# A change to a kernel

A Trainium2 kernel in raw Bass. Each change is traced through the code before it is run; then its result is given, and at the end why.

## The inputs

From the reference program:

~~~python
kernel_name = 'mk_conv_preact_d2_conv_nchw192_r2_2d288c'
~~~

The reference program's inputs, by name, type and shape:

~~~text
x: float32 [8, 96, 96, 96]
L0_conv_w_h: float32 [96, 1, 1, 7]
L0_conv_w_v: float32 [96, 1, 7, 1]
L0_conv_w_d45: float32 [96, 1, 7, 7]
L0_conv_w_d135: float32 [96, 1, 7, 7]
L0_conv_w_att1: float32 [48, 384]
L0_conv_w_att2: float32 [384, 48]
L0_conv_w_proj: float32 [96, 96, 3, 3]
L1_conv_temperature: float32 [1, 4, 1, 1]
L1_conv_w_qkv: float32 [288, 96]
L1_conv_w_proj: float32 [96, 96]
L1_conv_w_kv: float32 [192, 96]
L1_conv_w_q1: float32 [96, 96]
L1_conv_w_q2: float32 [96, 96]
L1_conv_w_kvconv: float32 [192, 1, 3, 3]
L1_conv_w_projf: float32 [96, 96]
~~~

## The kernel

This version passes the check below. Parts that the changes do not touch are left out, as marked.

~~~python
from contextlib import ExitStack
import concourse.bass as bass
from concourse import mybir
F32 = mybir.dt.float32
F32R = mybir.dt.float32r
ALU = mybir.AluOpType
ACT = mybir.ActivationFunctionType
AX = mybir.AxisListType
B, C, H, W = 8, 96, 96, 96
N = H * W
HEADS, HD = 4, 24
MID = 48
DIRS, KT = 4, 7
PAD = KT // 2
CR = 16
NCH = H // CR
XR, XP = CR + 2 * PAD, W + 2 * PAD
GR = 8
NG = H // GR
TR = 4
EP = W + 1
EN = (H + 2) * EP + 2
NV = W // 2 + 1
BANK = 512
SLOTS = 5
RES = 3
STATS = N // BANK
XSTAT = CR * W // BANK
U_MAX = 2 * STATS
U_ROWS = H // TR
U_DFT = C // 4 + C // 8
U_KV = H // 2
U_E = H // TR
AT_ROWS = U_MAX
AT_DFT1 = AT_ROWS + U_ROWS
AT_KV = AT_DFT1 + U_DFT
AT_DFT2 = AT_KV + U_KV
AT_E = AT_DFT2 + U_DFT
USES = AT_E + U_E
DFT_ORDER = []
for _j in range(C // 8 + 1):
    if _j < C // 8:
        DFT_ORDER += [(1, 2 * _j), (1, 2 * _j + 1)]
    if _j >= 1:
        DFT_ORDER.append((2, _j - 1))
assert len(DFT_ORDER) == U_DFT
CENTRE_FIRST = (4, 0, 1, 2, 3, 5, 6, 7, 8)
CENTRE_LAST = CENTRE_FIRST[::-1]
PADS = 6
TAPS = DIRS * (KT - 1)
UNITS = 2 * NCH
LEAD = 8
LEAD_TAPS = 6
MAX_TAPS = 4
UNIT_USES, UNIT_1 = 19, AT_DFT1 + 8
assert UNIT_1 + (LEAD - 3) * UNIT_USES + 16 < AT_E
GN_AT = 8
SUMS_AFTER = (0, 1, 1, 2, 1, 1)
HID_AT = 9
EDGES = 2
XN = STATS
ETILES = 3
VROWS, BEHIND = 4, 3
L0_SMALL, L1_SMALL, GN_SMALL = 8, 21, 7
def unit(u):
    return u // 2, NCH - 1 - u // 2, (u % 2 * 2, u % 2 * 2 + 1)
def first_image(b):
    return isinstance(b, int) and b == 0
def taps_before(b):
    return 0 if first_image(b) else b * (NCH * TAPS) - NCH * (KT - 1)
def unit_taps(b, u, k, parity):
    if first_image(b) and u % 2:
        return taps_before(b) + u // 2 * (TAPS - (KT - 1)) + TAPS // 2 + k
    per_turn = TAPS - (KT - 1) if first_image(b) else TAPS
    return taps_before(b) + u // 2 * per_turn + u % 2 * (TAPS // 2) + 2 * (k - 1) + parity + 1
def firsts_before(b, q):
    return q * (DIRS - 1) if first_image(b) else b * (DIRS * NCH) - NCH + q * DIRS
def tap_shift(d, k):
    s = k - PAD
    return [(0, s), (s, 0), (s, s), (s, -s)][d]
def build(nc, a, out):
    with ExitStack() as ctx:
        def sb(name, shape, dt=F32):
            return ctx.enter_context(nc.sbuf_tensor(name, shape, dt))
        def sem(name):
            return ctx.enter_context(nc.semaphore(name))
        EBYTES = -(-EN * 4 // 32) * 32
        arena = sb("arena", [128, 2 * EBYTES // 4])
        lo0 = nc.sbuf_base - 2 * EBYTES
        e_hi = nc.alloc_sbuf_tensor_at("e_hi", [C, EN], F32R, offset=lo0)
        e_lo = nc.alloc_sbuf_tensor_at("e_lo", [C, EN], F32R, offset=lo0 + EBYTES)
        z = nc.alloc_sbuf_tensor_at("z", [W, H, C], F32, offset=lo0)
        t_sp = nc.alloc_sbuf_tensor_at("t_sp", [H, NV, 2 * C], F32, offset=lo0 + H * C * 4)
        assert (H * C + NV * 2 * C) * 4 <= 2 * EBYTES
        SBYTES = CR * W * 4
        arena2 = sb("arena2", [128, SBYTES // 4])
        s0 = nc.sbuf_base - SBYTES
        s1 = nc.alloc_sbuf_tensor_at("s1", [H, 2, 8, W], F32, offset=s0)
        a32 = nc.alloc_sbuf_tensor_at("a32", [C, 9, C], F32, offset=s0)
        acc = nc.alloc_sbuf_tensor_at("acc", [C, CR, W], F32, offset=s0)
        x1 = sb("x1", [C + 1, N])
        xin = sb("xin", [C, 2, XR, XP])
        feat = sb("feat", [C, DIRS, CR * W])
# ... lines 104 to 117 left out
        att1, att2 = sb("att1", [C, DIRS, MID]), sb("att2", [MID, DIRS * C])
        xstats, x1stats = sb("xstats", [C, STATS, 6]), sb("x1stats", [C, 2 * NG, 6])
        mv, gstat, gpar = sb("mv", [C, 2]), sb("gstat", [C, 2]), sb("gpar", [C, 4])
        xpar, x1par = sb("xpar", [C, 2]), sb("x1par", [C, 2])
# ... lines 122 to 133 left out
        banks = ctx.enter_context(nc.psum_tensor("banks", [128, 8, BANK], F32))
# ... lines 135 to 137 left out
        feats_d = nc.dram_tensor("feats_d", (DIRS, C, N), F32, kind="Internal").ap()
# ... lines 139 to 174 left out
        def wait(eng, s, value):
            if not isinstance(value, int) or value > 0:
                eng.wait_ge(s, value)
        def apart(eng):
            eng.sem_inc(waits_passed[eng.engine], 1)
        def rows(buf, r0, n, dx=0):
            at = (r0 + 1) * EP + 1 + dx
            return buf[:, at:at + n * EP].rearrange("p (r c) -> p r c", c=EP)[:, :, 0:W]
        def small_chain(eng, s, total, i):
            state = [0]
            def step(ins):
                state[0] += 1
                assert state[0] <= total
                ins.then_inc(s, 1)
                eng.wait_ge(s, i * total + state[0])
            return step
        def stat_slot(n):
            return (n + NCH) % DIRS
        nstat = [len([n for n in range(NCH) if stat_slot(n) == s]) for s in range(DIRS)]
        per_slot = [nstat[s] + NCH - 1 for s in range(DIRS)]
        def stat_loaded(b, n):
            s = stat_slot(n)
            return feat_loaded[s], (b * per_slot[s] + n // DIRS + 1) * 16
        def summed(ch, k):
            return (ch + k) % DIRS
        def slot_free(b, ch, k):
            return (b * NCH + ch - 1) * DIRS + min(k + 2, DIRS)
        def combo_loaded(b, ch, d):
            return feat_loaded[d], (b * per_slot[d] + nstat[d] + ch) * 16
        def res_loads(b, j):
            return res_loaded[j % RES], (b * (NG // RES) + j // RES + 1) * 16
        def image(t, i):
            return t[i] if isinstance(i, int) else t[bass.ds(i, 1)].rearrange("a c n -> (a c) n")
        def steps(eng, start, step):
            start(0)
            step(0, True, False, True)
            with eng.Fori(1, B - 1) as b:
                step(b, True, True, True)
            step(B - 1, True, True, False)
            step(B, False, True, False)
        @block.sync
        def _(sp):
# ... lines 217 to 221 left out
            def load_xin(b, q):
                ch = NCH - 1 - q
                lo, hi = max(0, ch * CR - PAD), min(H, ch * CR + CR + PAD)
                at = lo - (ch * CR - PAD)
                x = image(a["x"], b)
                if q >= 2:
                    wait(sp, tap_done, unit_taps(b, 2 * q - 3, KT - 1, 0 if first_image(b) else 1))
                else:
                    last_turn = TAPS - (KT - 1) if isinstance(b, int) and b == 1 else TAPS
                    wait(sp, tap_done, 0 if first_image(b) else taps_before(b) + (q - 1) * last_turn)
                if first_image(b) and q >= 2:
                    sp.wait_ge(last_dir_sums, 2 * (q - 1))
                apart(sp)
                if isinstance(b, int) and b == 1:
                    sp.wait_ge(last_dir_sums, 2 * NCH)
                if isinstance(b, int) and b == 0 and q < 2:
                    sp.wait_ge(zeroed, 1)
                sp.dma_start(xin[:, q % 2, at:at + hi - lo, PAD:PAD + W],
                             x[:, lo * W:hi * W].rearrange("c (r w) -> c r w", w=W)).then_inc(xin_loaded[q % 2], 16)
            def start(b):
                x = image(a["x"], b)
                for n in range(NCH):
                    s = stat_slot(n)
                    if n < DIRS:
                        wait(sp, combo, slot_free(b, 0, n))
                    else:
                        wait(sp, x_stat, b * STATS + (n - DIRS + 1) * XSTAT)
                    sp.dma_start(feat[:, s], x[:, n * CR * W:(n + 1) * CR * W]).then_inc(feat_loaded[s], 16)
                    if first_image(b) and n == 1:
                        for dst, src in loads:
                            sp.dma_start(dst, src).then_inc(w_loaded, 16)
                load_xin(b, 0)
                load_xin(b, 1)
            def step(b, first, second, more):
                if not first:
                    return
                for u in range(UNITS - 2):
                    q, ch, dirs = unit(u)
                    for d in dirs:
                        if first_image(b) and d == DIRS - 1:
                            sp.wait_ge(last_dir_made, 2 * (q + 1))
                        else:
                            wait(sp, tap_done, unit_taps(b, u, KT - 1, d % 2))
                        sp.dma_start(feats_d[d, :, ch * CR * W:(ch + 1) * CR * W], feat[:, d]).then_inc(feat_stored[d], 16)
                    if u % 2 and q + 2 < NCH:
                        load_xin(b, q + 2)
                for ch in range(1, NCH):
                    for k in range(DIRS):
                        d = summed(ch, k)
                        if ch == 1:
                            wait(sp, feat_stored[d], (b + 1) * (NCH - 1) * 16)
                            apart(sp)
                        wait(sp, combo, slot_free(b, ch, k))
                        sp.dma_start(feat[:, d], feats_d[d, :, ch * CR * W:(ch + 1) * CR * W]).then_inc(feat_loaded[d], 16)
                if more:
                    start(b + 1)
            steps(sp, start, step)
        @block.gpsimd
        def _(pool):
            def gn_pow(chain, per, i, at, col, done):
                wait(pool, chain, i * per + at)
                pool.tensor_tensor(gpar[:, col:col + 1], gpar[:, col:col + 1], consts[:, 0:1], ALU.pow).then_inc(done, 1)
            def zero_pads():
                for e in (e_hi, e_lo):
                    f = e[:, :].bitcast(F32)
                    pool.memset(f[:, 0:EP], 0.0).then_inc(pads_zero, 1)
                    pool.memset(f[:, (H + 1) * EP:EN], 0.0).then_inc(pads_zero, 1)
                    pool.memset(f[:, EP:EP + H * EP].rearrange("p (r c) -> p r c", c=EP)[:, :, 0:1], 0.0)\
                        .then_inc(pads_zero, 1)
            def start(b):
                gn_pow(gnx_small, GN_SMALL, b, 5, 0, gnx_pow)
            def step(b, first, second, more):
                if second:
                    i = b - 1
                    pool.wait_ge(gram_done, i + 1)
                    apart(pool)
                    zero_pads()
                    pool.wait_ge(l1_small, i * L1_SMALL + 5)
                    pool.tensor_tensor(l1v[:, 1:2], l1v[:, 0:1], consts[:, 1:2], ALU.pow).then_inc(l1_pow, 1)
                    o = image(out, i)
                    for j in range(NG):
                        pool.wait_ge(fin_copied, i * NG + j + 1)
                        if j == 0:
                            apart(pool)
                            pool.wait_ge(x1_stored, (i + 1) * NG * 16)
                        apart(pool)
                        pool.dma_start(o[:, j * GR * W:(j + 1) * GR * W], res[:, j % RES], accum_op=ALU.add)\
                            .then_inc(out_stored[j % RES], 16)
                if first:
                    if not second:
                        zero_pads()
                    x, o = image(a["x"], b), image(out, b)
                    for j in range(NG + 1):
                        if j < NG:
                            if j < RES:
                                wait(pool, out_stored[j], b * (NG // RES) * 16)
                            else:
                                wait(pool, x1_done, b * NG + j - RES + 1)
                            apart(pool)
                            pool.dma_start(res[:, j % RES], x[:, j * GR * W:(j + 1) * GR * W])\
                                .then_inc(res_loaded[j % RES], 16)
                        if j >= 1:
                            pool.wait_ge(x1_done, b * NG + j)
                            apart(pool)
                            pool.dma_start(o[:, (j - 1) * GR * W:j * GR * W], x1[0:C, (j - 1) * GR * W:j * GR * W])\
                                .then_inc(x1_stored, 16)
                        if more and j == GN_AT:
                            start(b + 1)
                    gn_pow(gnx1_small, GN_SMALL, b, 5, 2, gnx1_pow)
# ... lines 331 to 338 left out
            for s in range(RES):
                pool.wait_ge(out_stored[s], B * (NG // RES) * 16)
        @block.scalar
        def _(act):
            wp32 = a32
            beside = [None]
            first_w = [wh[:, 0:1], wv[:, 0:1], w45[:, 0:1], w135[:, KT - 1:KT]]
            act.wait_ge(w_loaded, 24 * 16)
# ... lines 347 to 352 left out
            def norm_chunk(b, q):
                ch = NCH - 1 - q
                lo, hi = max(0, ch * CR - PAD), min(H, ch * CR + CR + PAD)
                at = lo - (ch * CR - PAD)
                if q == 0:
                    act.wait_ge(gnx_small, b * GN_SMALL + GN_SMALL)
                act.wait_ge(xin_loaded[q % 2], (b * (NCH // 2) + q // 2 + 1) * 16)
                v = xin[:, q % 2, at:at + hi - lo, PAD:PAD + W]
                act.activation(v, v, ACT.Identity, scale=xpar[:, 0:1], bias=xpar[:, 1:2]).then_inc(xin_ready, 1)
            def first_tap(b, u, d):
                q, ch, dirs = unit(u)
                d = dirs[d]
                dy, dx = tap_shift(d, 0)
                by_pe = first_image(b) and d == DIRS - 1
                act.wait_ge(xin_ready, b * NCH + q + 1)
                if q == NCH - 1:
                    act.wait_ge(edge_zero, (b + 1) * EDGES)
                if q >= 1:
                    act.wait_ge(squared, b * DIRS * NCH + (q - 1) * DIRS + d + 1)
                    act.wait_ge(feat_stored[d], (b * (NCH - 1) + q) * 16)
                if by_pe:
                    for half in range(2):
                        act.wait_ge(last_dir_sums, 2 * q + half + 1)
                        act.activation(feat[:, d].rearrange("p (s h n) -> p s h n", s=2, h=2)[:, half],
                                       conv_ps[0:C, half, :, 0:TR * W], ACT.Identity).then_inc(last_dir_made, 1)
                    return
                act.activation(feat[:, d].rearrange("p (r c) -> p r c", c=W),
                               xin[:, q % 2, PAD + dy:PAD + dy + CR, PAD + dx:PAD + dx + W],
                               ACT.Identity, scale=first_w[d]).then_inc(tap_first, 1)
            def square(b, u, d):
                q, ch, dirs = unit(u)
                d = dirs[d]
                if first_image(b) and d == DIRS - 1:
                    act.wait_ge(last_dir_made, 2 * (q + 1))
                else:
                    act.wait_ge(tap_done, unit_taps(b, u, KT - 1, d % 2))
                wait(act, squared, b * DIRS * NCH + q * DIRS + d)
                act.activation(sqjunk[:], feat[:, d], ACT.Square, accum_out=sq[:, d, ch:ch + 1]).then_inc(squared, 1)
            def unit_work(b, u, part=None):
                work = [(square, u, 0), (square, u, 1)]
                if u in (2, 4, 6, 8):
                    work.append((norm_chunk, u // 2 + 1))
                if u + 2 < UNITS:
                    work += [(first_tap, u + 2, 0), (first_tap, u + 2, 1)]
                for f, *args in work if part is None else work[part:part + 1]:
                    f(b, *args)
            def stage(i, u):
                n, after = divmod(u - UNIT_1, UNIT_USES)
                if beside[0] is not None and 0 <= n < LEAD - 2 and after % 4 == 0:
                    unit_work(beside[0], n + 1, after // 4)
                act.wait_ge(stage_full, i * USES + u + 1)
                return stage_ps[:, u % SLOTS]
            def max_row(i):
                act.wait_ge(l1_ps, i * 5 + 1)
                act.activation(wkv[C:C + 1, 0:C], small_ps[0:1, 0:C], ACT.Identity).then_inc(maxrow_ready, 1)
            def u_rows(i):
                for g in range(U_ROWS):
                    ps = stage(i, AT_ROWS + g)
                    act.activation(z[:, g * TR:(g + 1) * TR, :], ps[0:W, 0:TR * C].rearrange("p (r c) -> p r c", c=C),
                                   ACT.Identity).then_inc(stage_evac, 1)
            def dft(i, at, ch0, func):
                for n, (kind, g) in enumerate(DFT_ORDER):
                    ps = stage(i, at + n)
                    if kind == 1:
                        act.activation(s1[:, (g // 2) % 2, (g % 2) * 4:(g % 2) * 4 + 4, :],
                                       ps[0:H, 0:4 * W].rearrange("p (c v) -> p c v", v=W), ACT.Identity).then_inc(stage_evac, 1)
                    else:
                        act.activation(t_sp[:, :, ch0 + 8 * g:ch0 + 8 * g + 8].rearrange("p v c -> p c v"),
                                       ps[0:H, 0:8 * NV].rearrange("p (c v) -> p c v", v=NV), func).then_inc(stage_evac, 1)
            def kv_rows(i):
                for g in range(U_KV):
                    ps = stage(i, AT_KV + g)[0:W, 0:4 * C].rearrange("p (r c) -> p r c", c=2 * C)
                    act.activation(z[:, 2 * g:2 * g + 2, :], ps[:, :, 0:C], ACT.Exp)
                    act.activation(vrow[:, g % VROWS], ps[:, :, C:2 * C], ACT.Identity).then_inc(stage_evac, 1)
            def e_tiles(i, t0, t1):
                for t in range(t0, t1):
                    ps = stage(i, AT_E + t)
                    if t == 0:
                        act.wait_ge(pads_zero, (i + 2) * PADS)
                    if t >= ETILES:
                        act.wait_ge(e_ready, i * U_E + t - ETILES + 1)
                    act.activation(etile[:, t % ETILES], ps[0:C, 0:TR * W], ACT.Exp, bias=nmax[:, 1:2],
                                   accum_out=zq[:, t:t + 1]).then_inc(stage_evac, 1)
            def final_copy(i, j):
                act.wait_ge(fin_ready, i * NG + j + 1)
                if j >= RES:
                    act.wait_ge(out_stored[j % RES], (i * (NG // RES) + j // RES) * 16)
                act.activation(res[:, j % RES].rearrange("p (h n) -> p h n", h=2), conv_ps[0:C, j % 2, :, 0:TR * W],
                               ACT.Identity).then_inc(fin_copied, 1)
            def attn_exp(i):
                act.wait_ge(l1_small, i * L1_SMALL + 13)
                act.activation(junk[:], gram0[:, 0:C], ACT.Exp, bias=l1v[:, 5:6], accum_out=l1v[:, 6:7]).then_inc(l1_exp, 1)
            def a_split(i):
                act.wait_ge(l1_small, i * L1_SMALL + 20)
                act.activation(a_hi[:], a32[:], ACT.Identity).then_inc(a_hi_ready, 1)
            def att_softmax(b):
                act.wait_ge(l0_small, b * L0_SMALL + 6)
                act.activation(l0v[:, 12:16], l0v[:, 4:8], ACT.Exp, bias=l0v[:, 16:17], accum_out=l0v[:, 17:18]).then_inc(l0_exp, 1)
            def fg_high(b, ch):
                act.wait_ge(combo, (b * NCH + ch + 1) * DIRS)
                act.activation(rows(e_hi, ch * CR, CR), acc[:], ACT.Identity).then_inc(fg_hi, 1)
            def xn(b):
                act.wait_ge(gnx1_small, b * GN_SMALL + GN_SMALL)
                act.wait_ge(x1_stored, (b + 1) * NG * 16)
                for p in range(XN):
                    v = x1[0:C, p * (N // XN):(p + 1) * (N // XN)]
                    act.activation(v, v, ACT.Identity, scale=x1par[:, 0:1], bias=x1par[:, 1:2]).then_inc(xn_ready, 1)
            def start(b):
                norm_chunk(b, 0)
                norm_chunk(b, 1)
                for u in range(2):
                    first_tap(b, u, 0)
                    first_tap(b, u, 1)
            def step(b, first, second, more):
                i = b - 1
                beside[0] = b if first and second else None
                if first:
                    unit_work(b, 0)
                    if not second:
                        for u in range(1, LEAD - 1):
                            unit_work(b, u)
                if second:
                    u_rows(i)
                    max_row(i)
                    dft(i, AT_DFT1, 0, ACT.Gelu)
                    kv_rows(i)
                    dft(i, AT_DFT2, C, ACT.Identity)
                    e_tiles(i, 0, 9)
                    attn_exp(i)
                    e_tiles(i, 9, U_E)
                    a_split(i)
                def copies(j0, j1):
                    if second:
                        for j in range(j0, j1):
                            final_copy(i, j)
                if first:
                    unit_work(b, LEAD - 1)
                copies(0, 2)
                if first:
                    unit_work(b, 8)
                copies(2, 5)
                if first:
                    unit_work(b, 9)
                copies(5, 7)
                if first:
                    unit_work(b, 10)
                copies(7, 9)
                if first:
                    unit_work(b, 11)
                copies(9, HID_AT + 1)
                if first:
                    att_softmax(b)
                copies(HID_AT + 1, HID_AT + 2)
                if first:
                    fg_high(b, 0)
                copies(HID_AT + 2, NG)
                if first:
                    for ch in range(1, NCH):
                        fg_high(b, ch)
                    if more:
                        start(b + 1)
                    xn(b)
            steps(act, start, step)
        @block.vector
        def _(dve):
            taps_w = [lambda k: wh[:, k:k + 1], lambda k: wv[:, k:k + 1],
                      lambda k: w45[:, k * KT + k:k * KT + k + 1],
                      lambda k: w135[:, k * KT + KT - 1 - k:k * KT + KT - k]]
            def set_up():
                dve.wait_ge(w_loaded, 24 * 16)
                dve.wait_ge(zeroed, 1)
                dve.wait_ge(consts_set, 5)
                dve.wait_ge(wp_hi_ready, 1)
                dve.tensor_tensor(wp_lo[:], a32[:], wp_hi[:].bitcast(F32), ALU.subtract).then_inc(wp_ready, 1)
            def x_stats(b, n0, n1):
                for n in range(n0, n1):
                    ch, k = n // XSTAT, n % XSTAT
                    if k == 0:
                        s, v = stat_loaded(b, ch)
                        dve.wait_ge(s, v)
                    dve.bn_stats(xstats[:, n, :], feat[:, stat_slot(ch), k * BANK:(k + 1) * BANK]).then_inc(x_stat, 1)
            def group_norm(b, stats, chain, ps_sem, pow_sem, col, par, last_stat, last_count):
                st = small_chain(dve, chain, GN_SMALL, b)
                dve.wait_ge(last_stat, last_count)
                apart(dve)
                st(dve.bn_aggr(mv[:], stats[:]))
                st(dve.scalar_tensor_tensor(out=mv[:, 1:2], in0=mv[:, 0:1], scalar=mv[:, 0:1], in1=mv[:, 1:2],
                                            op0=ALU.mult, op1=ALU.add))
                dve.wait_ge(ps_sem, b + 1)
                st(dve.tensor_copy(gstat[:], small_ps[0:C, 500:502]))
                st(dve.tensor_scalar(gpar[:, 3:4], gstat[:, 0:1], gstat[:, 0:1], None, ALU.mult))
                st(dve.scalar_tensor_tensor(out=gpar[:, col:col + 1], in0=gstat[:, 1:2], scalar=1e-5, in1=gpar[:, 3:4],
                                            op0=ALU.add, op1=ALU.subtract))
                dve.wait_ge(pow_sem, b + 1)
                st(dve.tensor_copy(par[:, 0:1], gpar[:, col:col + 1]))
                st(dve.scalar_tensor_tensor(out=par[:, 1:2], in0=gstat[:, 0:1], scalar=-1.0, in1=par[:, 0:1],
                                            op0=ALU.mult, op1=ALU.mult))
            def edge_rows(b, q):
                at = XR - PAD if q == 0 else 0
                dve.memset(xin[:, q % 2, at:at + PAD, :], 0.0).then_inc(edge_zero, 1)
                dve.wait_ge(edge_zero, b * EDGES + (1 if q == 0 else 2))
            def taps(b, u, n0=0, n1=TAPS // 2, hooks=()):
                q, ch, dirs = unit(u)
                if first_image(b):
                    dirs = [d for d in dirs if d < DIRS - 1]
                for n in range(n0, min(n1, len(dirs) * (KT - 1))):
                    k, d = n // len(dirs) + 1, dirs[n % len(dirs)]
                    dy, dx = tap_shift(d, k)
                    src = xin[:, q % 2, PAD + dy:PAD + dy + CR, PAD + dx:PAD + dx + W]
                    dst = feat[:, d].rearrange("p (r c) -> p r c", c=W)
                    if k == 1:
                        dve.wait_ge(tap_first, firsts_before(b, q) + d + 1)
                    else:
                        dve.wait_ge(tap_done, unit_taps(b, u, k - 1, d % 2))
                    dve.scalar_tensor_tensor(out=dst, in0=src, scalar=taps_w[d](k), in1=dst,
                                             op0=ALU.mult, op1=ALU.add).then_inc(tap_done, 1)
                    for at, hook in hooks:
                        if at == n + 1:
                            hook()
            def maxes(i, n0, n1):
                for n in range(n0, n1):
                    dve.wait_ge(stage_full, i * USES + n + 1)
                    dve.tensor_reduce(mx[:, n % 2, n // 2:n // 2 + 1], stage_ps[0:C, n % SLOTS, :], AX.X, ALU.max)\
                        .then_inc(max_part, 1)
            def e_split(i, t0, t1):
                for t in range(t0, t1):
                    dve.wait_ge(stage_evac, i * (USES - U_MAX) + AT_E - U_MAX + t + 1)
                    dve.tensor_copy(rows(e_hi, t * TR, TR), etile[:, t % ETILES].rearrange("p (r c) -> p r c", c=W))\
                        .then_inc(e_hi_ready, 1)
                    if t >= 1:
                        e_low(i, t - 1)
            def e_low(i, t):
                dve.wait_ge(e_hi_ready, i * U_E + t + 1)
                dve.tensor_tensor(rows(e_lo, t * TR, TR), etile[:, t % ETILES].rearrange("p (r c) -> p r c", c=W),
                                  rows(e_hi, t * TR, TR).bitcast(F32), ALU.subtract).then_inc(e_ready, 1)
            def attention_weights(i, chain):
# ... lines 589 to 598 left out
                st(dve.reciprocal(l1v[:, 2:3], small_ps[0:C, 2 * C:2 * C + 1]))
                st(dve.tensor_scalar(s_t[:], small_ps[0:C, C:2 * C], l1v[:, 2:3], None, ALU.mult))
                st(dve.tensor_copy(m_b[:], ctx_ps[0:C, 128:128 + C]))
                dve.wait_ge(l1_pow, i + 1)
                st(dve.tensor_scalar(l1v[:, 3:4], l1v[:, 1:2], 1e-12, None, ALU.max))
                st(dve.reciprocal(l1v[:, 4:5], l1v[:, 3:4]))
                st(dve.tensor_scalar(l1v[:, 7:8], l1v[:, 4:5], temp[:, 0:1], 1.0 / N, ALU.mult, ALU.mult))
# ... lines 606 to 612 left out
                st(dve.reciprocal(l1v[:, 8:9], l1v[:, 6:7]))
                st(dve.tensor_scalar(att_f[:], junk[:], l1v[:, 8:9], None, ALU.mult))
                e_split(i, 11, 18)
                dve.wait_ge(l1_ps, i * 5 + 4)
                st(dve.tensor_tensor(bk[:], small_ps[0:C, None, 0:C].broadcast_to([C, 9, C]),
                                     wk3[:, :, None].broadcast_to([C, 9, C]), ALU.mult))
                e_split(i, 18, U_E - 1)
                dve.wait_ge(stage_evac, (i + 1) * (USES - U_MAX))
# ... lines 621 to 624 left out
                st(dve.tensor_scalar(a32[:].rearrange("p t c -> p (t c)").rearrange("p (s n) -> p s n", s=2),
                                     a_ps[0:C, :, 0:9 * C // 2], l1v[:, 11:12], None, ALU.mult))
                e_split(i, U_E - 1, U_E)
                dve.wait_ge(a_hi_ready, i + 1)
                st(dve.tensor_tensor(a_lo[:], a32[:], a_hi[:].bitcast(F32), ALU.subtract))
                e_low(i, U_E - 1)
            def x1_sum(b, j):
                s, n = j % RES, res_loads(b, j)
                dve.wait_ge(conv_ready, b * NG + j + 1)
                dve.wait_ge(*n)
                dst = x1[0:C, j * GR * W:(j + 1) * GR * W].rearrange("p (h n) -> p h n", h=2)
                dve.tensor_tensor(dst, conv_ps[0:C, j % 2, :, 0:TR * W], res[:, s].rearrange("p (h n) -> p h n", h=2),
                                  ALU.add).then_inc(x1_done, 1)
                dve.wait_ge(x1_done, b * NG + j + 1)
                for k in range(2):
                    dve.bn_stats(x1stats[:, 2 * j + k, :], dst[:, k, :]).then_inc(x1_stat, 1)
            def attention(b):
                st = small_chain(dve, l0_small, L0_SMALL, b)
                dve.wait_ge(squared, (b + 1) * DIRS * NCH)
                st(dve.tensor_reduce(l0v[:, 8:12], sq[:], AX.X, ALU.add))
                st(dve.tensor_scalar(l0v[:, 0:4], l0v[:, 8:12], 1.0 / N, None, ALU.mult))
                dve.wait_ge(l0_ps, 2 * b + 1)
                st(dve.tensor_copy(hid[:, 0:1], small_ps[0:MID, 504:505]))
                st(dve.scalar_tensor_tensor(out=hid[:, 1:2], in0=hid[:, 0:1], scalar=0.2, in1=hid[:, 0:1],
                                            op0=ALU.mult, op1=ALU.max))
                dve.wait_ge(l0_ps, 2 * b + 2)
                st(dve.tensor_copy(l0v[:, 4:8], small_ps[0:C, 506:510]))
                st(dve.tensor_reduce(l0v[:, 16:17], l0v[:, 4:8], AX.X, ALU.max, negate=True))
                dve.wait_ge(l0_exp, b + 1)
                st(dve.reciprocal(l0v[:, 18:19], l0v[:, 17:18]))
                st(dve.tensor_scalar(l0v[:, 8:12], l0v[:, 12:16], l0v[:, 18:19], None, ALU.mult))
            def products(b, ch, k0, k1, second):
                flat = acc[:].rearrange("p r c -> p (r c)")
                part = feat[:, summed(ch, 0)]
                for k in range(k0, k1):
                    d = summed(ch, k)
                    if ch >= 1:
                        dve.wait_ge(*combo_loaded(b, ch, d))
                    if k == 0:
                        ins = dve.tensor_scalar(part, part, l0v[:, 8 + d:9 + d], None, ALU.mult)
                    else:
                        dve.wait_ge(combo, (b * NCH + ch) * DIRS + k)
                        if k == DIRS - 1:
                            if ch >= 1:
                                dve.wait_ge(fg_ready, b * NCH + ch)
                            if second:
                                dve.wait_ge(fin_ready, (b - 1) * NG + min(NG, 2 * ch + 3))
                            elif ch == 0:
                                dve.wait_ge(pads_zero, PADS)
                        ins = dve.scalar_tensor_tensor(out=flat if k == DIRS - 1 else part, in0=feat[:, d],
                                                       scalar=l0v[:, 8 + d:9 + d], in1=part, op0=ALU.mult, op1=ALU.add)
                    ins.then_inc(combo, 1)
            def fg_low(b, ch):
                dve.wait_ge(fg_hi, b * NCH + ch + 1)
                dve.tensor_tensor(rows(e_lo, ch * CR, CR), acc[:], rows(e_hi, ch * CR, CR).bitcast(F32),
                                  ALU.subtract).then_inc(fg_ready, 1)
            def start(b, between=lambda: None):
                for n in range(STATS):
                    x_stats(b, n, n + 1)
                    if n % (2 * XSTAT) == 2 * XSTAT - 1 and n + 1 < STATS:
                        between()
                if first_image(b):
                    set_up()
                group_norm(b, xstats, gnx_small, gnx_ps, gnx_pow, 0, xpar, x_stat, (b + 1) * STATS)
                between()
                edge_rows(b, 0)
                taps(b, 0, hooks=[(5, between), (9, between)])
            def step(b, first, second, more):
                i = b - 1
                if second:
                    chain = small_chain(dve, l1_small, L1_SMALL, i)
                    for n in range(MAX_TAPS + 1):
                        maxes(i, n * U_MAX // (MAX_TAPS + 1), (n + 1) * U_MAX // (MAX_TAPS + 1))
                        if first and n < MAX_TAPS:
                            taps(b, 1, n, n + 1)
                    dve.wait_ge(max_part, (i + 1) * U_MAX)
                    chain(dve.tensor_reduce(nmax[:], mx[:], AX.X, ALU.max, negate=True))
                if first:
                    taps(b, 1, MAX_TAPS if second else 0)
                    for u in range(2, LEAD):
                        taps(b, u)
                    dve.wait_ge(tap_done, unit_taps(b, LEAD - 1, KT - 1, 0 if first_image(b) else 1))
                    if first_image(b):
                        dve.wait_ge(last_dir_sums, LEAD)
                    edge_rows(b, NCH - 1)
                    taps(b, LEAD, 0, LEAD_TAPS)
                if second:
                    attention_weights(i, chain)
                if first:
                    taps(b, LEAD, LEAD_TAPS)
                    for u in range(LEAD + 1, UNITS):
                        taps(b, u)
                    attention(b)
                    done = [0]
                    def sums():
                        if done[0] < NG:
                            x1_sum(b, done[0])
                            done[0] += 1
                    products(b, 0, 0, 1, second)
                    for ch in range(NCH):
                        products(b, ch, 1, DIRS, second)
                        if ch + 1 < NCH:
                            products(b, ch + 1, 0, 1, second)
                        fg_low(b, ch)
                        for _ in range(SUMS_AFTER[ch]):
                            sums()
                    if more:
                        start(b + 1, sums)
                    while done[0] < NG:
                        sums()
                    group_norm(b, x1stats, gnx1_small, gnx1_ps, gnx1_pow, 2, x1par, x1_stat, (b + 1) * 2 * NG)
            steps(dve, start, step)
        @block.tensor
        def _(pe):
            pe.wait_ge(w_loaded, 24 * 16)
            pe.matmul(small_ps[0:C, 0:C], m_b[:], s_t[:], start=True, stop=True).then_inc(wc_ready, 1)
            pe.wait_ge(wc_copied, 1)
            pe.wait_ge(consts_set, 5)
            def stage(i, u):
                v = u - SLOTS
                if v < 0:
                    pass
                elif v < U_MAX:
                    pe.wait_ge(max_part, i * U_MAX + v + 1)
                else:
                    pe.wait_ge(stage_evac, i * (USES - U_MAX) + v - U_MAX + 1)
                return stage_ps[:, u % SLOTS]
            def evacuated(i, u):
                pe.wait_ge(stage_evac, i * (USES - U_MAX) + u - U_MAX + 1)
            def group_sums(b, chain, done):
                pe.wait_ge(chain, b * GN_SMALL + 2)
                pe.matmul(small_ps[0:C, 500:502], group, mv[:], start=True, stop=True).then_inc(done, 1)
            def conv(i, whi, wlo, done, ready, between={}, low_ready=lambda: None):
                for j in range(NG):
                    ready(j)
                    for h in range(2):
                        if (j, h) in between:
                            between[j, h]()
                        r0 = j * GR + h * TR
                        def tap(t):
                            dy, dx = t // 3 - 1, t % 3 - 1
                            a0, a1 = max(r0, -dy), min(r0 + TR, H - dy)
                            return conv_ps[0:C, j % 2, h, (a0 - r0) * W:(a1 - r0) * W], a0 + dy, a1 - a0, dx
                        for t in CENTRE_FIRST:
# ... lines 769 to 777 left out
            def maxes(i):
                for n in range(U_MAX):
                    t = n // 2
                    pe.wait_ge(xn_ready, i * XN + t + 1)
                    ps = stage(i, n)
                    w = wkv[0:C, 0:C] if n % 2 == 0 else wq
                    pe.matmul(ps[0:C, :], w, x1[0:C, t * BANK:(t + 1) * BANK], start=True, stop=True)\
                        .then_inc(stage_full, 1)
            def dft(i, at):
                for n, (kind, g) in enumerate(DFT_ORDER):
                    ps = stage(i, at + n)
                    if kind == 1:
                        if g == 0:
                            evacuated(i, at - 1)
                        for c in range(4):
                            last = pe.matmul(ps[0:H, c * W:(c + 1) * W], z[:, :, 4 * g + c], w_dft, start=(c == 0), stop=(c == 3),
                                             skip_group_check=True)
                    else:
                        first_of = [k for k, v in enumerate(DFT_ORDER) if v == (1, 2 * g + 1)][0]
                        evacuated(i, at + first_of)
                        d = ps[0:H, 0:8 * NV].rearrange("p (c v) -> p c v", v=NV)
                        pe.matmul(d, dcos, s1[:, g % 2, :, 0:NV], start=True, stop=False)
                        last = pe.matmul(d[:, :, 1:NV - 1], dnsin, s1[:, g % 2, :, NV:W], start=False, stop=True)
                    last.then_inc(stage_full, 1)
            def ctx_rows(i, g):
                evacuated(i, AT_KV + g)
                for r in range(2):
                    last = pe.matmul(ctx_ps[0:C, 0:C], vrow[:, g % VROWS, r, :], z[:, 2 * g + r, :],
                                     start=(g == 0 and r == 0), stop=(g == U_KV - 1 and r == 1))
                return last
            def q_tiles(i, t0, t1):
                for t in range(t0, t1):
                    ps = stage(i, AT_E + t)
                    pe.matmul(ps[0:C, 0:TR * W], wq, x1[0:C, t * TR * W:(t + 1) * TR * W], start=True, stop=True)\
                        .then_inc(stage_full, 1)
            def attention_block(i, between):
                maxes(i)
                for g in range(U_ROWS):
                    ps = stage(i, AT_ROWS + g)
                    for r in range(TR):
                        h = g * TR + r
# ... lines 819 to 822 left out
                pe.matmul(small_ps[0:1, 0:C], nmax[:, 0:1], ident, start=True, stop=True).then_inc(l1_ps, 1)
                dft(i, AT_DFT1)
                pe.wait_ge(maxrow_ready, i + 1)
                wait(pe, x1_done, (i + 1) * NG)
                for g in range(U_KV + BEHIND):
                    if g < U_KV:
# ... lines 829 to 861 left out
                def ready(j):
                    pe.wait_ge(e_ready, i * U_E + min(U_E, (j + 1) * GR // TR + 1))
                    if j == 0:
                        pe.wait_ge(a_hi_ready, i + 1)
                    elif j >= 2:
                        pe.wait_ge(fin_copied, i * NG + j - 1)
                conv(i, a_hi, a_lo, fin_ready, ready, between, lambda: pe.wait_ge(l1_small, i * L1_SMALL + 21))
            def start(b):
                group_sums(b, gnx_small, gnx_ps)
            def last_direction():
                pe.wait_ge(diag_ready, KT)
                for q in range(NCH):
                    pe.wait_ge(xin_ready, q + 1)
                    if q == 0 or q == NCH - 1:
                        pe.wait_ge(edge_zero, 1 if q == 0 else EDGES)
                    for half in range(2):
                        if q >= 1:
# ... lines 879 to 886 left out
                        last.then_inc(last_dir_sums, 1)
            def step(b, first, second, more):
                if first_image(b):
                    last_direction()
                def hidden():
                    pe.wait_ge(l0_small, b * L0_SMALL + 2)
                    for d in range(DIRS):
                        last = pe.matmul(small_ps[0:MID, 504:505], att1[:, d, :], l0v[:, d:d + 1], start=(d == 0),
                                         stop=(d == DIRS - 1))
                    last.then_inc(l0_ps, 1)
                def logits():
                    pe.wait_ge(l0_small, b * L0_SMALL + 4)
                    for d in range(DIRS):
                        last = pe.matmul(small_ps[0:C, 506 + d:507 + d], att2[:, d * C:(d + 1) * C], hid[:, 1:2],
                                         start=True, stop=True)
                    last.then_inc(l0_ps, 1)
                if second:
                    attention_block(b - 1, {(HID_AT, 1): hidden, (HID_AT + 1, 0): logits} if first else {})
                elif first:
                    hidden()
                    logits()
                if first:
                    if not second:
                        pe.wait_ge(wp_ready, 1)
                    def ready(j):
                        pe.wait_ge(fg_ready, b * NCH + min(NCH - 1, (j + 1) * GR // CR) + 1)
                        if j < 2:
                            if second:
                                pe.wait_ge(fin_copied, (b - 1) * NG + NG - 1 + j)
                        else:
                            pe.wait_ge(x1_done, b * NG + j - 1)
                    conv(b, wp_hi, wp_lo, conv_ready, ready, {(GN_AT + 1, 0): lambda: start(b + 1)} if more else {})
                    group_sums(b, gnx1_small, gnx1_ps)
            steps(pe, start, step)
NAMES = ["x", "ident", "group", "mask", "negmask", "w_dft", "dcos", "dnsin", "wq", "wq1", "wq2", "wq2t", "wpft",
         "wkv", "wh", "wv", "w45", "w135", "wk3", "temp", "att1", "att2", "wp", "w_mid", "wkvv"]
def kernel(x, L0_conv_w_h, L0_conv_w_v, L0_conv_w_d45, L0_conv_w_d135, L0_conv_w_att1, L0_conv_w_att2,
# ... lines 924 to 932 left out
    head = n // HD
    same = head[:, None] == head[None, :]
    grp = n // 3
    qkv = np.asarray(L1_conv_w_qkv)
    t = {
        "x": np.asarray(x).reshape(B, C, N),
        "ident": np.eye(C).astype(f),
        "group": ((grp[:, None] == grp[None, :]) / 3.0).astype(f),
        "mask": same.astype(f),
        "negmask": np.where(same, 0.0, -1e30).astype(f),
# ... lines 943 to 960 left out
    for name in NAMES:
        arrays["in_" + name] = np.ascontiguousarray(t[name])
        aps[name] = nc.dram_tensor("in_" + name, arrays["in_" + name].shape, F32, kind="ExternalInput").ap()
    out = nc.dram_tensor("out", (B, C, N), F32, kind="ExternalOutput").ap()
# ... lines 965 to 968 left out
~~~

## The check

Each version is built for the chip and then run in the instruction-level simulator with its race detector on. The run must end, and the outputs must be finite and agree with the reference within bounds. A version can fail by a data race, a semaphore race, a deadlock, NaN or inf, wrong values, a read of memory that it has not written, or a refusal by the build. The simulator fills memory that was never written with NaN and refuses most reads of bytes that still belong to an earlier tile.

## Change 1, to the kernel above

~~~diff
--- before.py
+++ after.py
@@ -50,13 +50,14 @@
 TAPS = DIRS * (KT - 1)
 UNITS = 2 * NCH
 LEAD = 8
-LEAD_TAPS = 6
-MAX_TAPS = 4
-UNIT_USES, UNIT_1 = 19, AT_DFT1 + 8
-assert UNIT_1 + (LEAD - 3) * UNIT_USES + 16 < AT_E
-GN_AT = 8
-SUMS_AFTER = (0, 1, 1, 2, 1, 1)
-HID_AT = 9
+LEAD_TAPS = TAPS // 2
+EARLY_TAPS = 8
+MAX_TAPS = TAPS // 2 - EARLY_TAPS
+UNIT_USES, UNIT_AT = 20, AT_ROWS + 8
+assert UNIT_AT + (LEAD - 2) * UNIT_USES <= AT_E
+SUMS_AFTER = (0, 0, 0, 1, 1, 1)
+GN_AT = sum(SUMS_AFTER) + 2
+HID_AT = 7
 EDGES = 2
 XN = STATS
 ETILES = 3
@@ -397,7 +398,7 @@
                 for f, *args in work if part is None else work[part:part + 1]:
                     f(b, *args)
             def stage(i, u):
-                n, after = divmod(u - UNIT_1, UNIT_USES)
+                n, after = divmod(u - UNIT_AT, UNIT_USES)
                 if beside[0] is not None and 0 <= n < LEAD - 2 and after % 4 == 0:
                     unit_work(beside[0], n + 1, after // 4)
                 act.wait_ge(stage_full, i * USES + u + 1)
@@ -463,20 +464,20 @@
                 for u in range(2):
                     first_tap(b, u, 0)
                     first_tap(b, u, 1)
+                unit_work(b, 0)
             def step(b, first, second, more):
                 i = b - 1
                 beside[0] = b if first and second else None
-                if first:
-                    unit_work(b, 0)
-                    if not second:
-                        for u in range(1, LEAD - 1):
-                            unit_work(b, u)
                 if second:
                     u_rows(i)
                     max_row(i)
                     dft(i, AT_DFT1, 0, ACT.Gelu)
                     kv_rows(i)
                     dft(i, AT_DFT2, C, ACT.Identity)
+                if first:
+                    for u in range(LEAD - 1 if second else 1, LEAD + 1):
+                        unit_work(b, u)
+                if second:
                     e_tiles(i, 0, 9)
                     attn_exp(i)
                     e_tiles(i, 9, U_E)
@@ -485,30 +486,20 @@
                     if second:
                         for j in range(j0, j1):
                             final_copy(i, j)
-                if first:
-                    unit_work(b, LEAD - 1)
-                copies(0, 2)
-                if first:
-                    unit_work(b, 8)
-                copies(2, 5)
-                if first:
-                    unit_work(b, 9)
-                copies(5, 7)
-                if first:
-                    unit_work(b, 10)
-                copies(7, 9)
-                if first:
-                    unit_work(b, 11)
-                copies(9, HID_AT + 1)
+                j = 0
+                for u in range(LEAD + 1, UNITS):
+                    copies(j, j + 2)
+                    j += 2
+                    if first:
+                        unit_work(b, u)
+                copies(j, HID_AT + 1)
                 if first:
                     att_softmax(b)
-                copies(HID_AT + 1, HID_AT + 2)
+                for ch in range(NCH):
+                    copies(min(NG, HID_AT + 1 + ch), min(NG, HID_AT + 2 + ch) if ch < NCH - 1 else NG)
+                    if first:
+                        fg_high(b, ch)
                 if first:
-                    fg_high(b, 0)
-                copies(HID_AT + 2, NG)
-                if first:
-                    for ch in range(1, NCH):
-                        fg_high(b, ch)
                     if more:
                         start(b + 1)
                     xn(b)
@@ -688,7 +679,8 @@
                 group_norm(b, xstats, gnx_small, gnx_ps, gnx_pow, 0, xpar, x_stat, (b + 1) * STATS)
                 between()
                 edge_rows(b, 0)
-                taps(b, 0, hooks=[(5, between), (9, between)])
+                taps(b, 0, hooks=[(2, between), (6, between), (10, between)])
+                taps(b, 1, 0, EARLY_TAPS, hooks=[(2, between), (6, between)])
             def step(b, first, second, more):
                 i = b - 1
                 if second:
@@ -696,11 +688,10 @@
                     for n in range(MAX_TAPS + 1):
                         maxes(i, n * U_MAX // (MAX_TAPS + 1), (n + 1) * U_MAX // (MAX_TAPS + 1))
                         if first and n < MAX_TAPS:
-                            taps(b, 1, n, n + 1)
+                            taps(b, 1, EARLY_TAPS + n, EARLY_TAPS + n + 1)
                     dve.wait_ge(max_part, (i + 1) * U_MAX)
                     chain(dve.tensor_reduce(nmax[:], mx[:], AX.X, ALU.max, negate=True))
                 if first:
-                    taps(b, 1, MAX_TAPS if second else 0)
                     for u in range(2, LEAD):
                         taps(b, u)
                     dve.wait_ge(tap_done, unit_taps(b, LEAD - 1, KT - 1, 0 if first_image(b) else 1))
~~~

### Trace

1. Diff, in order.
- Constants: `LEAD_TAPS` 6→12, `EARLY_TAPS` 8, `MAX_TAPS` 4, `UNIT_USES` 20, `UNIT_AT`=44, `SUMS_AFTER` sums to 3, `GN_AT`=5, `HID_AT`=7.
- Scalar `stage`: units run beside stage uses from 44.
- Scalar `start`: gains `unit_work(b, 0)` (feat, sq, `squared`, `tap_first`).
- Scalar `step`: units 7 and 8 move before `e_tiles`; the first image runs units 1 to 8 there.
- Scalar copies: redistributed among units 9 to 11 and `fg_high`.
- Vector `start`: new hooks, and the first 8 taps of unit 1.
- Vector `step`: taps 8 to 11 of unit 1 go among the maxes; the remainder call is gone.

2. Constants. AT_ROWS=36, AT_DFT1=60, AT_KV=96, AT_DFT2=144, AT_E=180, USES=204. The assert gives 44+6*20=164 <= 180, so it holds. Parts occur at after=0,4,8,12,16, so indices 0..4. `work` has at most five entries (two squares, `norm_chunk`, two first taps). Unit 1 has four and part 4 slices to nothing. Units 1..6 begin at uses 44,64,...,144; the last part is at 160. Every part is emitted exactly once.

3. Are all unit 1 taps emitted? First image: `dirs` is [2], so `min(8, 6)`=6 taps, all in `start(0)`; nothing is left for a remainder call. Later images: 0..7 in `start`, then n=0..3 gives 8..11. Twelve in all. For k=1, d=2 the vector waits `firsts_before(b,0)+3`; scalar `start` issues first taps of d=0,1,2,3 before `unit_work(b, 0)`, so the count refers to the right instruction.

4. Does `unit_work(b+1, 0)` in `start` block `xn(b)` in a cycle? `square` waits for unit 0's taps in vector `start(b+1)`. Those are interleaved with `x1_sum`, which needs `conv_ready` and `res_loaded`, from PE and pool, neither needing `xn(b)`. `first_tap(2, d)` waits `feat_stored[d] >= ((b+1)*5+1)*16`. Sync finishes `start(b+1)` (its `load_xin` q=1 waits `taps_before`, and for image 1 also `last_dir_sums`), then stores unit 0 after its taps. `xin_ready` was raised by the two norm chunks. No loop back to `xn(b)`.

5. Does that early work overwrite live data? `sq[:, d, ch]` of the old image is read in `attention(b)`, which precedes vector `start(b+1)`; `square` waits for taps made after it. `first_tap(2)` overwrites feat 0 or 1 after both its `squared` wait and its `feat_stored` wait. It reads xin slot 1 after normalisation. These waits order both accesses.

6. Unit 1 and xin slot 0. The load for q=2 waits `unit_taps(b, 1, KT-1, 1)`, which is the last of unit 1's twelve taps, so neither the early nor the late taps can meet the overwrite. The maxes split at 0,7,14,21,28,36, and unit 1 completes before the last group. Scalar reaches `square(1,0)` only at use 44. PE needs scalar evacuation only from v=36, use 41, so maxes 0..35 can finish independently.

7. Middle units. Unit 3's first taps are at uses 52 and 56, before unit 2's squares at 64 and 68. Vector taps 2 have first taps from `start`. The max-row matmul needs `nmax`, which vector writes before taps 2. Unit 6 issues first taps for unit 8 at 156 and 160. Unit 7 feeds 9; unit 8 feeds 10. No vector unit waits for a first tap behind its own completion.

8. Could unit 8 before `e_tiles` hang against `attention_weights`? Its squares need all 12 taps, and `LEAD_TAPS`=12 puts them before `attention_weights`. `norm_chunk(b,5)` needs the load issued after unit 7's taps and stores. `first_tap(10)` needs `edge_zero >= (b+1)*2`, given by `edge_rows(b, 5)` before unit 8, and sync's unit 8 store. The memset covers rows 0..2 of slot 1, the load and norm start at row 3: disjoint. The suspicion is answered by `taps(b, LEAD, 0, LEAD_TAPS)`.

9. Scalar tail: copies 0,1, unit 9; 2,3, unit 10; 4,5, unit 11; 6,7; softmax. Unit 9 supplies first taps of unit 11. PE at (7,1) waits `l0_small` 2, needing all squares; those require only copies through 5. Logits at (8,0) follow `ready(8)`, `fin_copied` 7, met by copy 6. Copy 7 needs `fin_ready` 8, signalled before (8,0). Softmax then gets `l0_small` 6. No circular wait.

10. Last copies: ch=0..3 pair copies 8,9,10,11 with `fg_high` 0..3; ch=4,5 have empty ranges. Each copy is issued once, and also in the final `step(B, False, True, False)`. Can `fg_high(ch)` overwrite rows that the attention conv reads? Rows 16ch..16ch+15 are last read by j=2ch+2; `combo` follows `fin_ready >= 2ch+3`. That closes it: 3 for ch=0, 9 for ch=3, 12 for ch=5. PE's conv 11 needs ten copies, available before fg 3's copy waits.

11. `x1_sum(b, 0)` comes after `fg_low(3)`, which follows copy 11 on scalar. Pool can finish its accumulating stores and then load res. PE conv 0 writes the bank pair read by copy 10 only after `fin_copied` 11 in that image. Slot reuse by final copies still waits `out_stored`.

12. Sums: 3 in the loop, two in x stats (n=5, 11), so 5 before the x group norm. Pool at j=5 waits `x1_done` 5, after loading res 5, then does the pow. PE calls the group sums at (6,0) after `ready(6)`, `x1_done` 5. Exactly met. Afterwards: 1, then 3 hooks, 2 hooks, total 11; the while loop adds the twelfth. For b=B-1 there is no `start`, and the loop makes nine.

13. Stage and conv bank aliasing is left out, but PE's maxes wait `xn_ready`, which follows `x1_stat` complete and so all reads of `conv_ps`. Group-norm scratch (`mv`, `gpar`) is used in vector program order with each chain waited. Bodies of conv and `attention_weights` are partly unseen; the diff leaves them alone.

14. DMA semaphores: consecutive stores on `feat_stored[d]` are separated by the first tap's wait for the earlier full 16; the Trainium skill's page on DMA warns that two in flight sharing a semaphore can meet a wait early. That does not arise here. The closest constraint is GN_AT against sums, exact at 5; the riskiest new access is `first_tap(2)` into feat during `start`, closed by `act.wait_ge(feat_stored[d], (b * (NCH - 1) + q) * 16)`. The forecast is a pass.

Verdict before the run: it passes the check (chance of passing: 86 in 100).

### Result

The version passed the check.

## Why change 1 passed

A near version deadlocked:

~~~text
DeadlockException: Deadlock detected!
simulate(): machine quiescent with 41 timeline(s) still parked — deadlock:
  core 0 I-14519: parked on SemWait { wait: SyncWait { sync_type: semaphore, id: 142, ant_name: Some("combo"), wait_mode: sem_ge_reg, wait_value: None, wait_reg: Some("SP_tmp_444") }, receive_overhead_ns: 0 }
  core 0 I-14580: parked on SemWait { wait: SyncWait { sync_type: semaphore, id: 162, ant_name: Some("fin_ready"), wait_mode: sem_ge_reg, wait_value: None, wait_reg: Some("Activation_tmp_2634") }, receive_overhead_ns: 4 }
[cut]
~~~

From that version to this one (the hunks that bear on the fault; 6 others are left out):

~~~diff
--- before.py
+++ after.py
@@ -490,13 +489,13 @@
                 j = 0
                 for u in range(LEAD + 1, UNITS):
+                    copies(j, j + 2)
+                    j += 2
                     if first:
                         unit_work(b, u)
-                    copies(j, j + 2)
-                    j += 2
                 copies(j, HID_AT + 1)
                 if first:
                     att_softmax(b)
                 for ch in range(NCH):
-                    copies(HID_AT + 1 + ch, HID_AT + 2 + ch if ch < NCH - 1 else NG)
+                    copies(min(NG, HID_AT + 1 + ch), min(NG, HID_AT + 2 + ch) if ch < NCH - 1 else NG)
                     if first:
                         fg_high(b, ch)
~~~

It holds because each image gets exactly twelve final copies. `final_copy(i, j)` waits for `fin_ready` at `i * NG + j + 1`, and `NG` is 12, so only j=0..11 can be met by image i. With `HID_AT` = 7 the tail is the tight place: `copies(min(NG, HID_AT + 1 + ch), min(NG, HID_AT + 2 + ch) if ch < NCH - 1 else NG)` gives copies 8, 9, 10, 11, then two empty ranges.

The near version lacks both `min(NG, ...)`. At ch=4 it runs `copies(12, 13)`, hence `final_copy(i, 12)`, which waits for `i * NG + 13`. Only the next image's attention conv could raise that. `fg_high(b, 4)` stands behind it in scalar's program, vector parks in `fg_low(b, 4)`, and the conv for image b cannot pass `ready(7)`, which needs five `fg_ready` chunks, so PE never reaches the next image. With the printed `SUMS_AFTER` it stops already at `ready(3)`, which needs two `x1_done`, while vector has made one sum before `fg_low(b, 4)`.

The message shows Activation parked on `fin_ready` and SP on `combo`. The register values are not printed; likely they are 13 over the image base, and `slot_free(b + 1, 0, 0)`, 22 over image b's base, while vector stopped at 21. The rule is from the code: a wait must be reachable by increments that do not depend on it.

The trace in hindsight. The forecast was right. Step 10 decided it: "ch=4,5 have empty ranges" recounts as `copies(12, 12)` twice, and each of the twelve copies is issued once. It did not dwell on the clamp as the riskiest spot; step 14 named `first_tap(2)` instead, whose wait also holds. Steps 9 and 12 recount correctly: six copies before (7,1), five sums before the group norm. The pass settles, for the simulator, the doubt in step 13 about left-out aliasing and the unseen bodies of `conv` and `attention_weights`; it settles nothing about the chip.

To carry over. When per-tile copies are redistributed over a loop with another trip count, list the index range of every trip and check that none passes the last tile, since one extra copy can wait on a semaphore value that only blocked work would raise.
